# A change to a kernel

A Trainium2 kernel in Tile for eight cores. Each change is traced through the code before it is run; then its result is given, and at the end why.

## The inputs

From the reference program:

~~~python
kernel_name = 'mk_decoder_preln_d1_seqx_r4_f9f6ab'
~~~

The reference program's inputs, by name, type and shape, before any split over the cores:

~~~text
x: bfloat16 [8, 256, 256]
ctx_1024: bfloat16 [8, 256, 256]
L0_attn_Wq: bfloat16 [256, 256]
L0_attn_bq: bfloat16 [256]
L0_attn_Wk: bfloat16 [256, 256]
L0_attn_bk: bfloat16 [256]
L0_attn_Wv: bfloat16 [256, 256]
L0_attn_bv: bfloat16 [256]
L0_attn_Wo: bfloat16 [256, 256]
L0_attn_bo: bfloat16 [256]
L0_xattn_Wq: bfloat16 [256, 256]
L0_xattn_Wk: bfloat16 [256, 256]
L0_xattn_Wv: bfloat16 [256, 256]
L0_xattn_Wfc: bfloat16 [256, 256]
L0_ffn_gamma: bfloat16 [256]
L0_ffn_beta: bfloat16 [256]
L0_ffn_Wg: bfloat16 [8, 256]
L0_ffn_W1: bfloat16 [8, 256, 1024]
L0_ffn_b1: bfloat16 [8, 1024]
L0_ffn_W2: bfloat16 [8, 1024, 256]
L0_ffn_b2: bfloat16 [8, 256]
~~~

## The kernel

This version passes the check below. Lines that stand in the diff are not repeated here, as marked.

~~~python
import numpy as np
import ml_dtypes
# ... lines 3 to 9 stand in the diff
OP = mybir.AluOpType
AX = mybir.AxisListType
ET = mybir.EngineType
P = 128
EPS = 1e-5
W = 256
def input_shard_spec():
    ax = ("core_a", "core_b", "hbm")
# ... lines 18 to 24 stand in the diff
    cb_[:, 0:128] = np.eye(128)
    cb_[:, 128:256] = np.kron(np.eye(8), np.ones((16, 16)))
# ... lines 27 to 98 stand in the diff
            V.memset(t[:], float(val))
# ... lines 100 to 232 stand in the diff
            V.scalar_tensor_tensor(prod[:, t, :], pc[t][:, 0:256], rk[:, t:t + 1], vv[:], OP.mult, OP.mult)
        pkv = bank()
        for m in range(2):
            for t in range(2):
# ... lines 237 to 282 stand in the diff
            for m in range(2):
# ... lines 284 to 319 stand in the diff
        V.tensor_scalar(ve1[:], pvar[:, 0:2], 1.0 / 256, EPS, OP.mult, OP.add)
# ... lines 321 to 455 stand in the diff
            for b in range(4):
                ph = bank(F32, [P, 2, W])
                T.matmul(d2(ph[:], "pe", e), b1t[:, e, :], d2(fsel[:, 2 * b:2 * b + 2, :], "pe", e), start=True, stop=False, skip_group_check=True)
                for j in range(2):
                    f = 2 * b + j
                    for k in range(2):
                        T.matmul(d1(ph[:, j, :], "pe", e), w1[e][:, k, f * P:(f + 1) * P], d1(xg[:, k, :], "pe", e), start=False, stop=(k == 1), skip_group_check=True)
                S.activation(d2(hh[:, 2 * b:2 * b + 2, :], "act", e), d2(ph[:], "act", e), AF.Gelu_apprx_tanh)
            return hh
        def l2(e, hh):
            py = bank(F32, [P, 2, W])
            for d in range(2):
# ... lines 468 to 505 stand in the diff
~~~

## The check

Each version is built for the chip and then run in the instruction-level simulator with its race detector on. The run must end, and the outputs must be finite and agree with the reference within bounds. A version can fail by a data race, a semaphore race, a deadlock, NaN or inf, wrong values, a read of memory that it has not written, or a refusal by the build. The simulator fills memory that was never written with NaN and refuses most reads of bytes that still belong to an earlier tile. Tile gives a tile its slot at its first write; tiles of one tag take their slots in the order in which the code first writes them, while other ready work may be reordered; a deadlock over slots is found when the kernel is built.

## Change 1, to the kernel above

~~~diff
--- before.py
+++ after.py
@@ -3,7 +3,6 @@
 from concourse import bass, mybir
 F32 = mybir.dt.float32
 BF = mybir.dt.bfloat16
-F16 = mybir.dt.float16
 I32 = mybir.dt.int32
 U32 = mybir.dt.uint32
 AF = mybir.ActivationFunctionType
@@ -18,7 +17,13 @@
     return {"x": (ax, None, None), "ctx_1024": (ax, None, None)}
 def kernel(tc, ins, outs):
     nc = tc.nc
-    out = outs[0]
+    with (
+        tc.sbuf_pool(name="sb", bufs=1) as sb,
+        tc.sbuf_pool(name="rot", bufs=4) as rot,
+        tc.psum_pool(name="ps", bufs=7) as ps,
+    ):
+        body(tc, nc, ins, outs[0], sb, rot, ps)
+def body(tc, nc, ins, out, sb, rot, ps):
     V, S, G, T, SY = nc.vector, nc.scalar, nc.gpsimd, nc.tensor, nc.sync
     g = lambda n: ins["L0_" + n]
     cb_ = np.zeros((P, 392), np.float32)
@@ -27,72 +32,49 @@
     cb_[:, 256:264] = np.kron(np.eye(8), np.ones((16, 1)))
     cb_[:, 264:392] = np.triu(np.ones((128, 128)), 1)
     cdram = nc.inline_tensor(cb_.astype(ml_dtypes.bfloat16), name="consts_bf")
-    sel_ = np.zeros((P, 8, W), np.float32)
-    for f in range(8):
-        sel_[f, f, :] = 1.0
-    seldram = nc.inline_tensor(sel_[:8].reshape(8, 8 * W).astype(ml_dtypes.bfloat16), name="consts_sel")
-    iodram = nc.inline_tensor(np.tile(np.arange(512, dtype=np.float16), (P, 1)), name="consts_io")
-    with (
-        tc.sbuf_pool(name="sb", bufs=1) as sb,
-        tc.sbuf_pool(name="rot", bufs=4) as rot,
-        tc.psum_pool(name="ps", bufs=7) as ps,
-    ):
-        def bank(dt=F32, shape=None):
-            return ps.tile(shape or [P, 512], dt, name="bank", tag="bank")
-        S.preload_act_table_set("natural_log_exp_and_others")
-        def ld(eng, name, shape, src, dt=BF):
-            t = sb.tile(shape, dt, name=name)
-            eng.dma_start(out=t[:], in_=src)
-            return t
-        nat = lambda ap: ap.rearrange("(t p) d -> p t d", p=P)
-        row = lambda ap: ap.rearrange("(o d) -> o d", o=1)
+    iodram = nc.inline_tensor(np.tile(np.arange(1, W + 1), (P, 1)).astype(ml_dtypes.bfloat16), name="consts_io")
+    def bank(dt=F32, shape=None):
+        return ps.tile(shape or [P, 512], dt, name="bank", tag="bank")
+    def ld(eng, name, shape, src, dt=BF):
+        t = sb.tile(shape, dt, name=name)
+        eng.dma_start(out=t[:], in_=src)
+        return t
+    nat = lambda ap: ap.rearrange("(t p) d -> p t d", p=P)
+    row = lambda ap: ap.rearrange("(o d) -> o d", o=1)
+    S.preload_act_table_set("natural_log_exp_and_others")
+    with tc.manual_schedule():
         xs = ld(SY, "xs", [P, 2, 256], nat(ins["x"][0, :, :]))
         cst = ld(S, "cst", [P, 392], cdram[:, :])
         ident, ltri = cst[:, 0:128], cst[:, 264:392]
         wk_n = ld(SY, "wk_n", [P, 2, 256], nat(g("attn_Wk")[:, :]))
         wq_n = ld(SY, "wq_n", [P, 2, 256], nat(g("attn_Wq")[:, :]))
         wv_n = ld(SY, "wv_n", [P, 2, 256], nat(g("attn_Wv")[:, :]))
+        cx = ld(SY, "cx", [P, 2, 256], nat(ins["ctx_1024"][0, :, :]))
         wo_n = ld(SY, "wo_n", [P, 2, 256], nat(g("attn_Wo")[:, :]))
-        cx = ld(SY, "cx", [P, 2, 256], nat(ins["ctx_1024"][0, :, :]))
         wkv = sb.tile([P, 2, 2, 256], BF, name="wkv")
         SY.dma_start(out=wkv[:, :, 0, :], in_=nat(g("xattn_Wk")[:, :]))
         SY.dma_start(out=wkv[:, :, 1, :], in_=nat(g("xattn_Wv")[:, :]))
         qm = sb.tile([P, 2, 2, 256], BF, name="qm")
         SY.dma_start(out=qm[:, :, 0, :], in_=nat(g("xattn_Wq")[:, :]))
         wfc = ld(SY, "wfc", [P, 2, 256], nat(g("xattn_Wfc")[:, :]))
-        brow = sb.tile([P, 3, 256], BF, name="brow")
-        V.memset(brow[:], 0.0)
-        vec = sb.tile([P, P], BF, name="vec")
-        V.memset(vec[:], 0.0)
-        wgn = sb.tile([P, 256], BF, name="wgn")
-        V.memset(wgn[:], 0.0)
-        for i, n in enumerate(["attn_bk", "attn_bv", "attn_bq"]):
+        iota = ld(SY, "iota", [P, W], iodram[:, :])
+        brow = sb.tile([1, 4, 256], BF, name="brow")
+        for i, n in enumerate(["attn_bk", "attn_bq", "attn_bv", "attn_bo"]):
             G.dma_start(out=brow[0:1, i, :], in_=row(g(n)[:]))
-        bob = ld(G, "bob", [P, 256], row(g("attn_bo")[:]).partition_broadcast(P))
-        G.dma_start(out=wgn[0:8, :], in_=g("ffn_Wg")[:, :])
-        gab = ld(G, "gab", [8, 256], row(g("ffn_gamma")[:]).partition_broadcast(8))
-        beb = ld(G, "beb", [8, 256], row(g("ffn_beta")[:]).partition_broadcast(8))
-        b2n = sb.tile([P, 256], BF, name="b2n")
-        V.memset(b2n[:], 0.0)
-        G.dma_start(out=b2n[0:8, :], in_=g("ffn_b2")[:, :])
-        G.dma_start(out=vec[16:18, :], in_=g("ffn_gamma")[:].rearrange("(t p) -> t p", p=P))
-        G.dma_start(out=vec[18:20, :], in_=g("ffn_beta")[:].rearrange("(t p) -> t p", p=P))
-        iota = ld(G, "iota", [P, 512], iodram[:, :], F16)
-        fsel = sb.tile([P, 8, W], BF, name="fsel")
-        G.memset(fsel[:], 0.0)
-        G.dma_start(out=fsel[0:8, :, :], in_=seldram[:, :].rearrange("p (f w) -> p f w", f=8))
-        b1t = sb.tile([P, 8, P], BF, name="b1t")
-        G.memset(b1t[:], 0.0)
-        G.dma_start(out=b1t[0:8, :, :], in_=g("ffn_b1")[:, :].rearrange("e (k f) -> k e f", f=P))
+        vin = sb.tile([10, 256], BF, name="vin")
+        G.dma_start(out=vin[0:8, :], in_=g("ffn_Wg")[:, :])
+        G.dma_start(out=vin[8:9, :], in_=row(g("ffn_gamma")[:]))
+        G.dma_start(out=vin[9:10, :], in_=row(g("ffn_beta")[:]))
+        b1t = sb.tile([8, 8, P], BF, name="b1t")
+        G.dma_start(out=b1t[:], in_=g("ffn_b1")[:, :].rearrange("e (k f) -> k e f", f=P))
+        b2n = sb.tile([8, 256], BF, name="b2n")
+        G.dma_start(out=b2n[:], in_=g("ffn_b2")[:, :])
         w1 = [sb.tile([P, 2, 1024], BF, name=f"w1_{e}") for e in range(8)]
         w2 = [sb.tile([P, 8, 256], BF, name=f"w2_{e}") for e in range(8)]
         for e in range(8):
             SY.dma_start(out=w1[e][:], in_=g("ffn_W1")[e, :, :].rearrange("(k p) f -> p k f", p=P))
             SY.dma_start(out=w2[e][:], in_=g("ffn_W2")[e, :, :].rearrange("(k p) d -> p k d", p=P))
-        one_row = sb.tile([P, 256], BF, name="one_row")
-        V.memset(one_row[:], 0.0)
-        V.memset(one_row[0:1, :], 1.0)
-        ones = sb.tile([P, 128], BF, name="ones")
+        ones = sb.tile([P, 512], BF, name="ones")
         V.memset(ones[:], 1.0)
         def cb(name, val):
             t = sb.tile([P, 1], F32, name=name)
@@ -100,133 +82,161 @@
             return t[:]
         LN16 = float(0.5 * np.log(65536.0))
         c_eps, c_eps10, c_ln16 = cb("c_eps", EPS), cb("c_eps10", 1e-10 / 1.00001), cb("c_ln16", LN16)
-        def transp(dst, src, eng):
-            pt = bank(BF, [P, 2, 256])
-            for t in range(2):
+        def warm(n):
+            pw = bank()
+            for _ in range(n):
+                T.matmul(pw[:], ones[:, 0:P], ones[:], start=True, stop=True)
+        def transp(src, ts=(0, 1), pt=None):
+            pt = pt or bank(BF, [P, 2, 256])
+            for t in ts:
                 for k in range(2):
                     T.transpose(pt[:, k, t * P:(t + 1) * P], src[:, t, k * P:(k + 1) * P], ident)
-            if dst is not None:
-                eng(dst, pt[:])
             return pt
         def rsq(dst, src, bias, tag):
             l = rot.tile(list(src.shape), F32, name="l", tag="rsq" + tag)
             S.activation(l[:], src, AF.Ln, bias=bias)
             S.activation(dst, l[:], AF.Exp, scale=-0.5)
+        def T2(name, w=256, dt=BF):
+            return sb.tile([P, 2, w], dt, name=name)
+        warm(7)
         mv = sb.tile([P, 2, 2], F32, name="mv")
         rstd = sb.tile([P, 2], F32, name="rstd")
-        h = sb.tile([P, 2, 256], BF, name="h")
+        h, hT, xc = T2("h"), T2("hT"), T2("xc")
+        sts = []
         for t in range(2):
             st = rot.tile([P, 6], F32, name="st")
             V.bn_stats(st[:], xs[:, t, :])
-            V.bn_aggr(mv[:, t, :], st[:])
+            sts.append(st)
+        for t in range(2):
+            V.bn_aggr(mv[:, t, :], sts[t][:])
         rsq(rstd[:], mv[:, :, 1], c_eps, "a")
+        wkT, wqT, wvT, woT, wocT = T2("wkT"), T2("wqT"), T2("wvT"), T2("woT"), T2("wocT")
+        pt = transp(wk_n)
+        S.copy(wkT[:], pt[:])
+        pt = transp(wq_n)
+        S.copy(wqT[:], pt[:])
         for t in range(2):
             V.tensor_scalar(h[:, t, :], xs[:, t, :], mv[:, t, 0:1], rstd[:, t:t + 1], OP.subtract, OP.mult)
-        hT = sb.tile([P, 2, 256], BF, name="hT")
-        transp(hT[:], h[:], V.tensor_copy)
-        wkT = sb.tile([P, 2, 256], BF, name="wkT")
-        wvT = sb.tile([P, 2, 256], BF, name="wvT")
-        wqT = sb.tile([P, 2, 256], BF, name="wqT")
-        woT = sb.tile([P, 2, 256], BF, name="woT")
-        wocT = sb.tile([P, 2, 256], BF, name="wocT")
-        transp(wkT[:], wk_n[:], S.copy)
-        transp(wqT[:], wq_n[:], S.copy)
-        transp(wvT[:], wv_n[:], V.tensor_copy)
-        pwo = transp(woT[:], wo_n[:], S.copy)
+        ph_ = bank(BF, [P, 2, 256])
+        for t in range(2):
+            transp(h, (t,), ph_)
+            V.tensor_copy(hT[:, :, t * P:(t + 1) * P], ph_[:, :, t * P:(t + 1) * P])
+        for t in range(2):
+            G.tensor_scalar(xc[:, t, :], xs[:, t, :], mv[:, t, 0:1], None, OP.subtract)
+        pt = transp(wv_n)
+        V.tensor_copy(wvT[:], pt[:])
+        ks, vs, qT = T2("ks"), T2("vs"), T2("qT")
+        pk = [bank() for _ in range(2)]
+        pq = bank(F32, [P, 2, 256])
+        o1 = ones[0:1, 0:P]
+        for t in range(2):
+            T.matmul(pk[t][:, 0:256], o1, brow[:, 0, :], start=True, stop=False)
+            for k in range(2):
+                T.matmul(pk[t][:, 0:256], hT[:, k, t * P:(t + 1) * P], wkT[:, k, :], start=False, stop=(k == 1))
+        for m in range(2):
+            T.matmul(pq[:, m, :], brow[:, 1, m * P:(m + 1) * P], ones[0:1, 0:256], start=True, stop=False)
+            for k in range(2):
+                T.matmul(pq[:, m, :], wqT[:, k, m * P:(m + 1) * P], hT[:, k, :], start=False, stop=(k == 1))
+        e_ = T2("phi_e", dt=F32)
+        m_ = T2("phi_m", dt=F32)
+        for t in range(2):
+            V.tensor_scalar(m_[:, t, :], pk[t][:, 0:256], 0.0, None, OP.min)
+            S.activation(e_[:, t, :], m_[:, t, :], AF.Exp)
+        eq, rq = T2("eq", dt=F32), T2("rq", dt=F32)
+        S.activation(rq[:], pq[:], AF.Relu, scale=-1.0)
+        S.activation(eq[:], rq[:], AF.Exp, scale=-1.0)
+        pv = bank(F32, [P, 2, 256])
+        for t in range(2):
+            T.matmul(pv[:, t, :], o1, brow[:, 2, :], start=True, stop=False)
+            for k in range(2):
+                T.matmul(pv[:, t, :], hT[:, k, t * P:(t + 1) * P], wvT[:, k, :], start=False, stop=(k == 1))
+        for t in range(2):
+            V.scalar_tensor_tensor(ks[:, t, :], pk[t][:, 0:256], 1.0, e_[:, t, :], OP.add, OP.max)
+        V.tensor_copy(vs[:], pv[:])
+        cT = T2("cT")
+        ptc = transp(cx)
+        V.tensor_copy(cT[:], ptc[:])
+        pto = transp(wo_n)
         pwm = bank()
         for k in range(2):
             for c in range(2):
                 T.matmul(pwm[:, k:k + 1], wo_n[:, c, k * P:(k + 1) * P], ones[:, 0:1], start=(c == 0), stop=(c == 1))
+        kvm = sb.tile([P, 2, 136], BF, name="kvm")
+        pzs = []
+        for m in range(2):
+            pz = bank()
+            for t in range(2):
+                T.matmul(pz[:, 0:128], ks[:, t, m * P:(m + 1) * P], vs[:, t, m * P:(m + 1) * P], start=(t == 0), stop=(t == 1))
+            for t in range(2):
+                T.matmul(pz[:, 128:136], ks[:, t, m * P:(m + 1) * P], ones[:, 0:8], start=(t == 0), stop=(t == 1))
+            pzs.append(pz)
+        V.scalar_tensor_tensor(qT[:], pq[:], 1.0, eq[:], OP.add, OP.max)
+        for m in range(2):
+            V.tensor_tensor(kvm[:, m, :], pzs[m][:, 0:136], cst[:, 128:264], OP.mult)
+        S.copy(woT[:], pto[:])
         wom = sb.tile([P, 2], F32, name="wom")
-        V.tensor_scalar(wom[:], pwm[:, 0:2], 1.0 / 256, None, OP.mult)
-        for k in range(2):
-            V.tensor_scalar(wocT[:, k, :], woT[:, k, :], wom[:, k:k + 1], None, OP.subtract)
-        mb = sb.tile([P, 1], F32, name="mb")
-        jb = sb.tile([P, 256], F32, name="jb")
-        S.activation(jb[:], bob[:], AF.Copy, scale=1.0 / 256, accum_out=mb[:])
-        mm = sb.tile([P, 2], F32, name="mm")
-        V.tensor_scalar(mm[:], mv[:, :, 0], mb[:, 0:1], None, OP.add)
-        xc = sb.tile([P, 2, 256], BF, name="xc")
-        for t in range(2):
-            V.scalar_tensor_tensor(xc[:, t, :], xs[:, t, :], mm[:, t:t + 1], bob[:], OP.subtract, OP.add)
-        xbc = sb.tile([P, 2, 256], F32, name="xbc")
-        for t in range(2):
-            G.tensor_tensor(xbc[:, t, :], xs[:, t, :], bob[:], OP.add)
-            G.tensor_tensor(xbc[:, t, :], xbc[:, t, :], cx[:, t, :], OP.add)
-        ks = sb.tile([P, 2, 256], BF, name="ks")
-        vs = sb.tile([P, 2, 256], BF, name="vs")
-        qT = sb.tile([P, 2, 256], BF, name="qT")
-        pk = [bank() for _ in range(2)]
-        pq = bank(F32, [P, 2, 256])
-        for t in range(2):
-            T.matmul(pk[t][:, 0:256], one_row[:, 0:P], brow[:, 0, :], start=True, stop=False)
-            for k in range(2):
-                T.matmul(pk[t][:, 0:256], hT[:, k, t * P:(t + 1) * P], wkT[:, k, :], start=False, stop=(k == 1))
-        for m in range(2):
-            T.matmul(pq[:, m, :], brow[:, 2, m * P:(m + 1) * P], one_row[:, 0:256], start=True, stop=False)
-            for k in range(2):
-                T.matmul(pq[:, m, :], wqT[:, k, m * P:(m + 1) * P], hT[:, k, :], start=False, stop=(k == 1))
-        for t in range(2):
-            e = rot.tile([P, 256], F32, name="phi_e")
-            m_ = rot.tile([P, 256], F32, name="phi_m")
-            V.tensor_scalar(m_[:], pk[t][:, 0:256], 0.0, None, OP.min)
-            S.activation(e[:], m_[:], AF.Exp)
-            V.scalar_tensor_tensor(ks[:, t, :], pk[t][:, 0:256], 1.0, e[:], OP.add, OP.max)
-        for t in range(2):
-            T.matmul(pk[t][:, 256:512], one_row[:, 0:P], brow[:, 1, :], start=True, stop=False)
-            for k in range(2):
-                T.matmul(pk[t][:, 256:512], hT[:, k, t * P:(t + 1) * P], wvT[:, k, :], start=False, stop=(k == 1))
-        eq = sb.tile([P, 2, 256], F32, name="eq")
-        rq = sb.tile([P, 2, 256], F32, name="rq")
-        S.activation(rq[:], pq[:], AF.Relu, scale=-1.0)
-        S.activation(eq[:], rq[:], AF.Exp, scale=-1.0)
-        V.scalar_tensor_tensor(qT[:], pq[:], 1.0, eq[:], OP.add, OP.max)
-        for t in range(2):
-            S.copy(vs[:, t, :], pk[t][:, 256:512])
-        kvm = sb.tile([P, 2, 136], BF, name="kvm")
-        for m in range(2):
-            pz = bank()
-            for t in range(2):
-                T.matmul(pz[:, 0:128], ks[:, t, m * P:(m + 1) * P], vs[:, t, m * P:(m + 1) * P], start=(t == 0), stop=(t == 1))
-            for t in range(2):
-                T.matmul(pz[:, 128:136], ks[:, t, m * P:(m + 1) * P], ones[:, 0:8], start=(t == 0), stop=(t == 1))
-            V.tensor_tensor(kvm[:, m, :], pz[:, 0:136], cst[:, 128:264], OP.mult)
-        o = sb.tile([P, 2, 256], BF, name="o")
-        oT = sb.tile([P, 2, 256], BF, name="oT")
+        S.mul(wom[:], pwm[:, 0:2], 1.0 / 256)
+        for k in range(2):
+            G.tensor_scalar(wocT[:, k, :], woT[:, k, :], wom[:, k:k + 1], None, OP.subtract)
+        boc = sb.tile([1, 256], BF, name="boc")
+        bom = sb.tile([1, 2], F32, name="bom")
+        junkb = sb.tile([1, 256], F32, name="junkb")
+        S.activation(junkb[:], brow[:, 3, :], AF.Copy, scale=1.0 / 256, accum_out=bom[:, 0:1])
+        G.tensor_scalar(boc[:], brow[:, 3, :], bom[:, 0:1], None, OP.subtract)
+        pc = [bank() for _ in range(2)]
+        for k in range(2):
+            T.matmul(pc[0][:], cT[:, k, 0:P], wkv[:, k, :, :].rearrange("p a b -> p (a b)"), start=(k == 0), stop=(k == 1))
+        o, oT = T2("o"), T2("oT")
         po_ = bank(BF, [P, 2, 256])
+        pns = []
         for t in range(2):
             pn = bank()
             pnv = pn[:, 0:272].rearrange("p (m c) -> p m c", m=2)
             for m in range(2):
                 T.matmul(pnv[:, m, :], qT[:, m, t * P:(t + 1) * P], kvm[:, m, :], start=True, stop=True)
+            pns.append(pnv)
+        for k in range(2):
+            T.matmul(pc[1][:], cT[:, k, P:2 * P], wkv[:, k, :, :].rearrange("p a b -> p (a b)"), start=(k == 0), stop=(k == 1))
+        rs = []
+        for t in range(2):
             r = rot.tile([P, 2, 8], F32, name="rden")
-            V.tensor_scalar(r[:], pnv[:, :, 128:136], 1e-6, None, OP.add)
+            V.tensor_scalar(r[:], pns[t][:, :, 128:136], 1e-6, None, OP.add)
+            rs.append(r)
+        r2s = []
+        for t in range(2):
             r2 = rot.tile([P, 2, 8], F32, name="rden2")
-            V.reciprocal(r2[:], r[:])
+            V.reciprocal(r2[:], rs[t][:])
+            r2s.append(r2)
+        nk = sb.tile([P, 2], F32, name="nk")
+        rk = sb.tile([P, 2], F32, name="rk")
+        for t in range(2):
             for m in range(2):
                 V.tensor_tensor(
                     o[:, t, m * P:(m + 1) * P].rearrange("p (h e) -> p h e", e=16),
-                    pnv[:, m, 0:128].rearrange("p (h e) -> p h e", e=16),
-                    r2[:, m, :].unsqueeze(2).to_broadcast([P, 8, 16]),
+                    pns[t][:, m, 0:128].rearrange("p (h e) -> p h e", e=16),
+                    r2s[t][:, m, :].unsqueeze(2).to_broadcast([P, 8, 16]),
                     OP.mult,
                 )
-            for m in range(2):
-                T.transpose(po_[:, m, t * P:(t + 1) * P], o[:, t, m * P:(m + 1) * P], ident)
-            S.copy(oT[:, :, t * P:(t + 1) * P], po_[:, :, t * P:(t + 1) * P])
-        cT = sb.tile([P, 2, 256], BF, name="cT")
-        transp(cT[:], cx[:], V.tensor_copy)
-        prod = sb.tile([P, 2, 256], BF, name="prod")
-        nk = sb.tile([P, 2], F32, name="nk")
-        rk = sb.tile([P, 2], F32, name="rk")
-        pc = [bank() for _ in range(2)]
-        for t in range(2):
-            for k in range(2):
-                T.matmul(pc[t][:], cT[:, k, t * P:(t + 1) * P], wkv[:, k, :, :].rearrange("p a b -> p (a b)"), start=(k == 0), stop=(k == 1))
             junk = rot.tile([P, 256], F32, name="junk")
             S.activation(junk[:], pc[t][:, 0:256], AF.Square, accum_out=nk[:, t:t + 1])
+            transp(o, (t,), po_)
+            V.tensor_copy(oT[:, :, t * P:(t + 1) * P], po_[:, :, t * P:(t + 1) * P])
+        xT, xsq = T2("x1cT"), T2("xsq")
+        pxs = []
+        for c in range(2):
+            px = bank()
+            for t in range(2):
+                T.matmul(px[:, t * P:(t + 1) * P], xc[:, t, c * P:(c + 1) * P], ident, start=(t == 0), stop=False, skip_group_check=True)
+            T.matmul(px[:, 0:256], boc[:, c * P:(c + 1) * P], ones[0:1, 0:256], start=False, stop=False, skip_group_check=True)
+            for m in range(2):
+                T.matmul(px[:, 0:256], wocT[:, m, c * P:(c + 1) * P], oT[:, m, :], start=False, stop=(m == 1), skip_group_check=True)
+            pxs.append(px)
+        V.tensor_copy(xT[:, 0, :], pxs[0][:, 0:256])
+        S.copy(xT[:, 1, :], pxs[1][:, 0:256])
         V.tensor_scalar(nk[:], nk[:], 1e-24, None, OP.max)
         S.activation(nk[:], nk[:], AF.Ln, scale=65536.0)
         S.activation(rk[:], nk[:], AF.Exp, scale=-0.5, bias=c_ln16)
+        prod = T2("prod")
         for t in range(2):
             vv = rot.tile([P, 256], F32, name="vv")
             S.copy(vv[:], pc[t][:, 256:512])
@@ -237,46 +247,47 @@
                 T.matmul(pkv[:, m:m + 1], prod[:, t, m * P:(m + 1) * P], ones[:, 0:1], start=(t == 0), stop=(t == 1))
         kvc = sb.tile([P, 2], F32, name="kvc")
         V.tensor_copy(kvc[:], pkv[:, 0:2])
-        gc = sb.tile([P, 256], F32, name="gc")
-        gs = sb.tile([P, 2], F32, name="gs")
-        V.memset(gs[:], 0.0)
-        ghl = sb.tile([P, 2, 256], BF, name="ghl")
-        G.memset(ghl[:], 0.0)
-        V.scalar_tensor_tensor(gc[0:8, :], wgn[0:8, :], float(1.00001 ** -0.5), gab[:], OP.mult, OP.mult, accum_out=gs[0:8, 0:1])
-        V.tensor_scalar(gs[0:8, 0:1], gs[0:8, 0:1], 1.0 / 256, None, OP.mult)
-        V.tensor_scalar(gc[0:8, :], gc[0:8, :], gs[0:8, 0:1], None, OP.subtract)
-        V.tensor_copy(ghl[0:8, 0, :], gc[0:8, :])
-        V.tensor_tensor(ghl[0:8, 1, :], gc[0:8, :], ghl[0:8, 0, :], OP.subtract)
-        jb2 = sb.tile([P, 256], F32, name="jb2")
-        V.scalar_tensor_tensor(jb2[0:8, :], wgn[0:8, :], 1.0, beb[:], OP.mult, OP.mult, accum_out=gs[0:8, 1:2])
-        dg = sb.tile([P, 8], F32, name="dg")
-        V.memset(dg[:], 0.0)
-        V.tensor_scalar(dg[0:8, :], cst[0:8, 0:8], gs[0:8, 1:2], None, OP.mult)
+        wfs = sb.tile([P, 2, 264], BF, name="wfs")
+        for m in range(2):
+            V.tensor_scalar(wfs[:, m, 0:256], wfc[:, m, :], kvc[:, m:m + 1], None, OP.mult)
+        pvi = bank()
+        for k in range(2):
+            T.matmul(pvi[:, k * 10:k * 10 + 10], vin[:, k * P:(k + 1) * P], ident[0:10, 0:10], start=True, stop=True)
+        cols = sb.tile([P, 2, 10], F32, name="cols")
+        V.tensor_copy(cols[:], pvi[:, 0:20].rearrange("p (k e) -> p k e", k=2))
+        gam = sb.tile([P, 2], F32, name="gam")
+        V.tensor_scalar(gam[:], cols[:, :, 8], float(1.00001 ** -0.5), None, OP.mult)
+        bet = cols[:, :, 9]
+        gb = sb.tile([P, 2, 16], F32, name="gb")
+        for k in range(2):
+            V.tensor_scalar(gb[:, k, 0:8], cols[:, k, 0:8], gam[:, k:k + 1], None, OP.mult)
+            V.tensor_scalar(gb[:, k, 8:16], cols[:, k, 0:8], cols[:, k, 9:10], None, OP.mult)
         onef = sb.tile([P, P], F32, name="onef")
-        G.memset(onef[:], 1.0)
-        pg = bank(BF, [P, 2, 2, P])
-        for j in range(2):
-            for k in range(2):
-                T.transpose(pg[:, j, k, :], ghl[:, j, k * P:(k + 1) * P], ident)
+        V.memset(onef[:], 1.0)
+        pgs = bank()
+        for k in range(2):
+            T.matmul(pgs[:, 0:16], onef[:], gb[:, k, :], start=(k == 0), stop=(k == 1))
+        gsb = sb.tile([P, 16], F32, name="gsb")
+        V.tensor_copy(gsb[:], pgs[:, 0:16])
+        cbias = gsb[:, 8:16]
+        gcen = sb.tile([P, 2, 8], F32, name="gcen")
         gT = sb.tile([P, 2, 2, 8], BF, name="gT")
-        V.tensor_copy(gT[:], pg[:, :, :, 0:8])
-        pcb = bank()
-        T.matmul(pcb[:, 0:8], onef[:], dg[:], start=True, stop=True)
-        cbias = sb.tile([P, 8], F32, name="cbias")
-        V.tensor_copy(cbias[:], pcb[:, 0:8])
-        wfT = sb.tile([P, 2, 256], BF, name="wfT")
-        transp(wfT[:], wfc[:], S.copy)
+        for k in range(2):
+            V.scalar_tensor_tensor(gcen[:, k, :], gsb[:, 0:8], -1.0 / 256, gb[:, k, 0:8], OP.mult, OP.add)
+        V.tensor_copy(gT[:, 0, :, :], gcen[:])
+        V.tensor_tensor(gT[:, 1, :, :], gcen[:], gT[:, 0, :, :], OP.subtract)
+        wfT, wxqT = T2("wfT"), T2("wxqT")
+        pt = transp(wfc)
+        V.tensor_copy(wfT[:], pt[:])
+        pt = transp(qm[:, :, 0, :])
+        S.copy(wxqT[:], pt[:])
         pfg = bank()
         for m in range(2):
             for j in range(2):
                 for k in range(2):
                     T.matmul(pfg[:, m * 8:m * 8 + 8], wfT[:, k, m * P:(m + 1) * P], gT[:, j, k, :], start=(j + k == 0), stop=(j + k == 2))
-        wfs = sb.tile([P, 2, 264], BF, name="wfs")
-        for m in range(2):
-            V.tensor_scalar(wfs[:, m, 0:256], wfc[:, m, :], kvc[:, m:m + 1], None, OP.mult)
+        for m in range(2):
             V.tensor_scalar(wfs[:, m, 256:264], pfg[:, m * 8:m * 8 + 8], kvc[:, m:m + 1], None, OP.mult)
-        wxqT = sb.tile([P, 2, 256], BF, name="wxqT")
-        transp(wxqT[:], qm[:, :, 0, :], S.copy)
         mg = sb.tile([P, 2, 8], BF, name="mg")
         for c in range(2):
             pm = bank()
@@ -284,36 +295,21 @@
                 T.matmul(pm[:, 0:264], wxqT[:, m, c * P:(c + 1) * P], wfs[:, m, :], start=(m == 0), stop=(m == 1))
             S.copy(qm[:, c, 1, :], pm[:, 0:256])
             V.tensor_copy(mg[:, c, :], pm[:, 256:264])
-        pv = bank(BF, [P, P])
-        T.transpose(pv[:], vec[:], ident)
-        cols = sb.tile([P, 20], F32, name="cols")
-        V.tensor_copy(cols[:], pv[:, 0:20])
-        io8 = sb.tile([P, 8], F32, name="io8")
-        V.tensor_copy(io8[:], iota[:, 0:8])
-        gam = sb.tile([P, 2], F32, name="gam")
-        V.tensor_scalar(gam[:], cols[:, 16:18], float(1.00001 ** -0.5), None, OP.mult)
-        bet = cols[:, 18:20]
-        xT = sb.tile([P, 2, 256], BF, name="x1cT")
-        xsq = sb.tile([P, 2, 256], BF, name="xsq")
-        for c in range(2):
-            px = bank()
-            for t in range(2):
-                T.matmul(px[:, t * P:(t + 1) * P], xc[:, t, c * P:(c + 1) * P], ident, start=(t == 0), stop=False, skip_group_check=True)
-            for m in range(2):
-                T.matmul(px[:, 0:256], wocT[:, m, c * P:(c + 1) * P], oT[:, m, :], start=False, stop=(m == 1), skip_group_check=True)
-            (V.tensor_copy if c == 0 else S.copy)(xT[:, c, :], px[:, 0:256])
         for c in range(2):
             V.tensor_tensor(xsq[:, c, :], xT[:, c, :], xT[:, c, :], OP.mult)
-        y1 = sb.tile([P, 2, 256], F32, name="y1")
-        for t in range(2):
-            pa = bank()
-            for m in range(2):
-                T.matmul(pa[:, 0:256], oT[:, m, t * P:(t + 1) * P], woT[:, m, :], start=(m == 0), stop=(m == 1))
-            V.tensor_tensor(y1[:, t, :], pa[:, 0:256], xbc[:, t, :], OP.add)
         pvar = bank()
         for t in range(2):
             for c in range(2):
                 T.matmul(pvar[:, t:t + 1], xsq[:, c, t * P:(t + 1) * P], ones[:, 0:1], start=(c == 0), stop=(c == 1))
+        pa = bank(F32, [P, 2, 256])
+        for t in range(2):
+            T.matmul(pa[:, t, :], ident, xs[:, t, :], start=(t == 0), stop=False, skip_group_check=True)
+            T.matmul(pa[:, t, :], ident, cx[:, t, :], start=False, stop=False, skip_group_check=True)
+            T.matmul(pa[:, t, :], o1, brow[:, 3, :], start=False, stop=False, skip_group_check=True)
+            for m in range(2):
+                T.matmul(pa[:, t, :], oT[:, m, t * P:(t + 1) * P], woT[:, m, :], start=False, stop=(m == 1), skip_group_check=True)
+        y1 = T2("y1", dt=F32)
+        S.copy(y1[:], pa[:])
         ve1 = sb.tile([P, 2], F32, name="ve1")
         iv1 = sb.tile([P, 2], F32, name="iv1")
         lb1 = sb.tile([P, 2], F32, name="lb1")
@@ -321,135 +317,134 @@
         V.reciprocal(iv1[:], ve1[:])
         S.activation(lb1[:], ve1[:], AF.Ln)
         V.tensor_scalar(lb1[:], lb1[:], -0.5, LN16, OP.mult, OP.add)
-        x2 = sb.tile([P, 2, 256], F32, name="x2")
+        x2 = T2("x2", dt=F32)
+        z = T2("z")
         mv2 = sb.tile([P, 2, 2], F32, name="mv2")
         nq = sb.tile([P, 2], F32, name="nq")
         rn = sb.tile([P, 2], F32, name="rn")
-        z = sb.tile([P, 2, 256], BF, name="z")
         s2 = sb.tile([P, 2], F32, name="s2")
-        lg = sb.tile([P, 2, 8], F32, name="lg")
-        r0 = sb.tile([P, 2, 8], F32, name="r0")
+        lg = T2("lg", 8, F32)
+        r0 = T2("r0", 8, F32)
+        prs, pos_ = [], []
         for t in range(2):
             po = bank()
-            pr = bank()
+            tt = slice(t * P, (t + 1) * P)
+            for c in range(2):
+                T.matmul(po[:], xT[:, c, tt], qm[:, c, :, :].rearrange("p a b -> p (a b)"), start=(c == 0), stop=(c == 1))
+            pos_.append(po)
+        pr = bank(F32, [P, 2, 16])
+        for t in range(2):
             tt = slice(t * P, (t + 1) * P)
             for j in range(2):
                 for k in range(2):
-                    T.matmul(pr[:, 0:8], cT[:, k, tt], gT[:, j, k, :], start=(j + k == 0), stop=False)
-            for c in range(2):
-                T.matmul(po[:], xT[:, c, tt], qm[:, c, :, :].rearrange("p a b -> p (a b)"), start=(c == 0), stop=(c == 1))
+                    T.matmul(pr[:, t, 0:8], cT[:, k, tt], gT[:, j, k, :], start=(j + k == 0), stop=False)
             for j in range(2):
                 for k in range(2):
-                    T.matmul(pr[:, 0:8], xT[:, k, tt], gT[:, j, k, :], start=False, stop=(j + k == 2))
+                    T.matmul(pr[:, t, 0:8], xT[:, k, tt], gT[:, j, k, :], start=False, stop=(j + k == 2))
             for k in range(2):
-                T.matmul(pr[:, 8:16], xT[:, k, tt], mg[:, k, :], start=(k == 0), stop=(k == 1))
-            V.tensor_copy(r0[:, t, :], pr[:, 0:8])
+                T.matmul(pr[:, t, 8:16], xT[:, k, tt], mg[:, k, :], start=(k == 0), stop=(k == 1))
+        for t in range(2):
             junk = rot.tile([P, 256], F32, name="junk")
-            S.activation(junk[:], po[:, 0:256], AF.Square, accum_out=nq[:, t:t + 1])
-            V.tensor_scalar(nq[:, t:t + 1], nq[:, t:t + 1], iv1[:, t:t + 1], 1e-24, OP.mult, OP.max)
-            S.activation(rn[:, t:t + 1], nq[:, t:t + 1], AF.Ln, scale=65536.0)
+            S.activation(junk[:], pos_[t][:, 0:256], AF.Square, accum_out=nq[:, t:t + 1])
+        V.tensor_copy(r0[:], pr[:, :, 0:8])
+        V.tensor_tensor(nq[:], nq[:], iv1[:], OP.mult)
+        V.tensor_scalar(nq[:], nq[:], 1e-24, None, OP.max)
+        S.activation(rn[:], nq[:], AF.Ln, scale=65536.0)
+        for t in range(2):
             S.activation(rn[:, t:t + 1], rn[:, t:t + 1], AF.Exp, scale=-0.5, bias=lb1[:, t:t + 1])
-            V.scalar_tensor_tensor(x2[:, t, :], po[:, 256:512], rn[:, t:t + 1], y1[:, t, :], OP.mult, OP.add)
-            V.scalar_tensor_tensor(r0[:, t, :], pr[:, 8:16], rn[:, t:t + 1], r0[:, t, :], OP.mult, OP.add)
+        sts = []
+        for t in range(2):
+            V.scalar_tensor_tensor(x2[:, t, :], pos_[t][:, 256:512], rn[:, t:t + 1], y1[:, t, :], OP.mult, OP.add)
+            V.scalar_tensor_tensor(r0[:, t, :], pr[:, t, 8:16], rn[:, t:t + 1], r0[:, t, :], OP.mult, OP.add)
             st = rot.tile([P, 6], F32, name="st")
             V.bn_stats(st[:], x2[:, t, :])
-            V.bn_aggr(mv2[:, t, :], st[:])
-            rsq(s2[:, t:t + 1], mv2[:, t, 1:2], c_eps10, "b")
-            V.scalar_tensor_tensor(lg[:, t, :], r0[:, t, :], s2[:, t:t + 1], cbias[:], OP.mult, OP.add)
-            V.tensor_scalar(z[:, t, :], x2[:, t, :], mv2[:, t, 0:1], s2[:, t:t + 1], OP.subtract, OP.mult)
-        mx = sb.tile([P, 2, 8], F32, name="mx")
-        ix = sb.tile([P, 2, 8], U32, name="ix")
+            sts.append(st)
+        for t in range(2):
+            V.bn_aggr(mv2[:, t, :], sts[t][:])
+        rsq(s2[:], mv2[:, :, 1], c_eps10, "b")
+        s3 = sb.tile([P, 2], F32, name="s3")
+        rsq(s3[:], mv2[:, :, 1], c_eps, "c")
+        mx = T2("mx", 8, F32)
+        ix = T2("ix", 8, U32)
+        for t in range(2):
+            V.scalar_tensor_tensor(lg[:, t, :], r0[:, t, :], s2[:, t:t + 1], cbias, OP.mult, OP.add)
         for t in range(2):
             V.max(mx[:, t, :], lg[:, t, :])
+        for t in range(2):
             V.max_index(ix[:, t, :], mx[:, t, :], lg[:, t, :])
+        io8 = sb.tile([P, 8], F32, name="io8")
+        V.tensor_scalar(io8[:], iota[:, 0:8], -1.0, None, OP.add)
         io8b = io8[:].unsqueeze(1).to_broadcast([P, 2, 8])
         oh = sb.tile([P, 2, 2, 8], F32, name="oh")
         for j in range(2):
             V.tensor_tensor(oh[:, j, :, :], io8b, ix[:, :, j:j + 1].to_broadcast([P, 2, 8]), OP.is_equal)
-        sel = sb.tile([P, 2, 8], BF, name="sel")
+        sel = T2("sel", 8)
         V.tensor_tensor(sel[:], oh[:, 0, :, :], oh[:, 1, :, :], OP.add)
         pp = bank(F32, [P, 64])
-        for t in range(2):
-            T.matmul(pp[:, 16:24], ones[:], sel[:, t, :], start=(t == 0), stop=(t == 1))
         T.matmul(pp[:, 0:8], ltri, sel[:, 0, :], start=True, stop=True)
         T.matmul(pp[:, 8:16], ltri, sel[:, 1, :], start=True, stop=False)
-        T.matmul(pp[:, 8:16], ones[:], sel[:, 0, :], start=False, stop=True)
+        T.matmul(pp[:, 8:16], ones[:, 0:P], sel[:, 0, :], start=False, stop=True)
+        for t in range(2):
+            T.matmul(pp[:, 16:24], ones[:, 0:P], sel[:, t, :], start=(t == 0), stop=(t == 1))
+        for t in range(2):
+            V.tensor_scalar(z[:, t, :], x2[:, t, :], mv2[:, t, 0:1], s2[:, t:t + 1], OP.subtract, OP.mult)
+        pos = T2("pos", 8, F32)
+        V.scalar_tensor_tensor(pos[:], pp[:, 0:16].rearrange("p (t e) -> p t e", t=2), 1.0, sel[:], OP.add, OP.mult)
         ci = sb.tile([1, 8], I32, name="ci")
         V.tensor_scalar(ci[0:1, :], pp[0:1, 16:24], 1.0, None, OP.max)
-        pos = sb.tile([P, 2, 8], F32, name="pos")
-        V.scalar_tensor_tensor(pos[:], pp[:, 0:16].rearrange("p (t e) -> p t e", t=2), 1.0, sel[:], OP.add, OP.mult)
         WHY = "sums of 0/1 selections of this core's 256 tokens"
         engs = {"pe": (T, ET.PE), "act": (S, ET.Activation), "dve": (V, ET.DVE)}
         r1, r2 = {}, {}
-        for key, (eng, et) in engs.items():
+        def load_counts(key):
+            eng, et = engs[key]
+            k1, kw, k2 = eng.to_reg(1), eng.to_reg(W), eng.to_reg(2)
             _, cnt = nc.values_load_multi_w_load_instructions(ci[0:1, :], engines=[et], min_val=1, max_val=256, skip_runtime_bounds_check_because=WHY)
             for e in range(8):
                 r1[key, e], r2[key, e] = eng.shape_register(e), eng.shape_register(8 + e)
-                eng.move_shape([r1[key, e], r2[key, e]], [[(1, cnt[e])], [(1, cnt[e]), (W, 2)]])
+            u = [(k1, k1)] * 3
+            for e in range(0, 8, 2):
+                eng.move_shape(
+                    [r1[key, e], r2[key, e], r1[key, e + 1], r2[key, e + 1]],
+                    [s for c in (cnt[e], cnt[e + 1]) for s in ([(k1, c)] + u, [(k1, c), (kw, k2)] + u[:2])],
+                )
         def d1(ap, key, e):
             return ap.shape_from_register(r1[key, e])
         def d2(ap, key, e):
             return ap.shape_from_register(r2[key, e])
-        nm = sb.tile([P, 2], F32, name="nm")
-        ex = sb.tile([P, 2, 8], F32, name="ex")
-        ssum = sb.tile([P, 2], F32, name="ssum")
-        dn = sb.tile([P, 2], F32, name="dn")
-        gt = sb.tile([P, 2, 2], F32, name="gt")
-        gate = sb.tile([P, 2, P], BF, name="gate")
-        gatef = sb.tile([P, 2, 8], F32, name="gatef")
-        gT2 = sb.tile([P, 2, P], BF, name="gT2")
-        G.memset(gate[:], 0.0)
-        def gates():
-            V.tensor_scalar(nm[:], mx[:, :, 0], -1.0, None, OP.mult)
-            for t in range(2):
-                S.activation(ex[:, t, :], mx[:, t, :], AF.Exp, bias=nm[:, t:t + 1], accum_out=ssum[:, t:t + 1])
-            V.scalar_tensor_tensor(dn[:], ssum[:], 1e-9, ex[:, :, 1], OP.mult, OP.add)
-            V.tensor_scalar(dn[:], dn[:], 1.0, None, OP.add)
-            V.reciprocal(gt[:, 0, :], dn[:])
-            V.tensor_tensor(gt[:, 1, :], gt[:, 0, :], ex[:, :, 1], OP.mult)
-            for t in range(2):
-                V.tensor_scalar(gatef[:, t, :], oh[:, 0, t, :], gt[:, 0, t:t + 1], None, OP.mult)
-                V.scalar_tensor_tensor(gatef[:, t, :], oh[:, 1, t, :], gt[:, 1, t:t + 1], gatef[:, t, :], OP.mult, OP.add)
-            V.tensor_copy(gate[:, :, 0:8], gatef[:])
-            pt = bank(BF, [P, 2, P])
-            for t in range(2):
-                T.transpose(pt[:, t, :], gate[:, t, :], ident)
-            V.tensor_copy(gT2[:], pt[:])
-            for t in range(2):
-                T.matmul(acc[:, t, :], gT2[:, t, :], b2n[:], start=(t == 0), stop=False, skip_group_check=True)
-        s3 = sb.tile([P, 2], F32, name="s3")
-        res = sb.tile([P, 2, 256], F32, name="res")
-        def residual():
-            rsq(s3[:], mv2[:, :, 1], c_eps, "c")
-            for t in range(2):
-                tmp = rot.tile([P, 256], F32, name="tmp")
-                G.tensor_scalar(tmp[:], x2[:, t, :], mv2[:, t, 0:1], s3[:, t:t + 1], OP.subtract, OP.mult)
-                G.tensor_tensor(res[:, t, :], x2[:, t, :], tmp[:], OP.add)
-        ye = [sb.tile([P, 2, W], BF, name=f"ye{i}") for i in range(2)]
+        ye = [T2(f"ye{i}", W) for i in range(2)]
         for y in ye:
             G.memset(y[:], 0.0)
+        fsel = sb.tile([8, 8, W], BF, name="fsel")
+        G.tensor_copy(fsel[:], ident[0:8, 0:8].unsqueeze(2).to_broadcast([8, 8, W]))
         acc = ps.tile([P, 2, 256], F32, name="acc", tag="acc", bufs=1)
-        def gather(e):
+        def onehot(e):
             pm_ = rot.tile([P, 2, W], BF, name="pm", bufs=2)
             for t in range(2):
-                V.tensor_scalar(pm_[:, t, :], iota[:, 1:W + 1], pos[:, t, e:e + 1], None, OP.is_equal)
+                V.tensor_scalar(pm_[:, t, :], iota[:], pos[:, t, e:e + 1], None, OP.is_equal)
+            return pm_
+        def gather_mm(e, pm_):
             px = bank(F32, [P, 2, W])
-            xg = rot.tile([P, 2, W], BF, name="xg", bufs=2)
             for k in range(2):
                 for t in range(2):
                     T.matmul(d1(px[:, k, :], "pe", e), z[:, t, k * P:(k + 1) * P], d1(pm_[:, t, :], "pe", e), start=(t == 0), stop=(t == 1))
+            return px
+        def gather_ev(e, px):
+            xg = rot.tile([P, 2, W], BF, name="xg", bufs=2)
+            for k in range(2):
                 V.tensor_scalar(d1(xg[:, k, :], "dve", e), d1(px[:, k, :], "dve", e), gam[:, k:k + 1], bet[:, k:k + 1], OP.mult, OP.add)
             return xg
-        def scat(e):
+        def scat_w(e):
             pw = rot.tile([P, 2, W], BF, name="pw", bufs=2)
             for t in range(2):
-                V.tensor_scalar(pw[:, t, :], iota[:, 1:W + 1], pos[:, t, e:e + 1], gatef[:, t, e:e + 1], OP.is_equal, OP.mult)
+                G.tensor_scalar(pw[:, t, :], iota[:], pos[:, t, e:e + 1], gatef[:, t, e:e + 1], OP.is_equal, OP.mult)
+            return pw
+        def scat_t(e, pw):
             pt = bank(BF, [P, 2, 2, P])
             for j in range(2):
                 for t in range(2):
                     T.transpose(pt[:, j, t, :], pw[:, t, j * P:(j + 1) * P], ident)
             gs_ = rot.tile([P, 2, 2, P], BF, name="gs_", bufs=2)
-            V.tensor_copy(gs_[:], pt[:])
+            S.copy(gs_[:], pt[:])
             return gs_
         def l1(e, xg):
             hh = rot.tile([P, 8, W], BF, name="hh", bufs=2)
@@ -468,38 +463,80 @@
                 for f in range(8):
                     T.matmul(d1(py[:, d, :], "pe", e), w2[e][:, f, d * P:(d + 1) * P], d1(hh[:, f, :], "pe", e), start=(f == 0), stop=(f == 7))
             V.tensor_copy(d2(ye[e % 2][:], "dve", e), d2(py[:], "dve", e))
-        def back(e, gs_):
+        def back_t(e):
             pt = bank(BF, [P, 2, 256])
             for j in range(2):
                 for d in range(2):
                     T.transpose(pt[:, j, d * P:(d + 1) * P], ye[e % 2][:, d, j * P:(j + 1) * P], ident)
             ys = rot.tile([P, 2, 256], BF, name="ys", bufs=2)
             V.tensor_copy(ys[:], pt[:])
+            return ys
+        def back_mm(e, ys, gs_):
             for t in range(2):
                 for j in range(2):
                     T.matmul(acc[:, t, :], gs_[:, j, t, :], ys[:, j, :], start=False, stop=(e == 7 and j == 1), skip_group_check=True)
-        xg = gather(0)
-        gates()
-        residual()
-        gs_ = scat(0)
+        pm0 = onehot(0)
+        nm = sb.tile([P, 2], F32, name="nm")
+        ex = T2("ex", 8, F32)
+        ssum = sb.tile([P, 2], F32, name="ssum")
+        dn = sb.tile([P, 2], F32, name="dn")
+        gt = sb.tile([P, 2, 2], F32, name="gt")
+        gate = T2("gate", 8)
+        gatef = T2("gatef", 8, F32)
+        V.tensor_scalar(nm[:], mx[:, :, 0], -1.0, None, OP.mult)
+        for t in range(2):
+            S.activation(ex[:, t, :], mx[:, t, :], AF.Exp, bias=nm[:, t:t + 1], accum_out=ssum[:, t:t + 1])
+        for key in engs:
+            load_counts(key)
+        px = gather_mm(0, pm0)
+        xg = gather_ev(0, px)
+        pm1 = onehot(1)
+        px = gather_mm(1, pm1)
+        V.scalar_tensor_tensor(dn[:], ssum[:], 1e-9, ex[:, :, 1], OP.mult, OP.add)
+        V.tensor_scalar(dn[:], dn[:], 1.0, None, OP.add)
+        V.reciprocal(gt[:, 0, :], dn[:])
+        V.tensor_tensor(gt[:, 1, :], gt[:, 0, :], ex[:, :, 1], OP.mult)
+        for t in range(2):
+            V.tensor_scalar(gatef[:, t, :], oh[:, 0, t, :], gt[:, 0, t:t + 1], None, OP.mult)
+            V.scalar_tensor_tensor(gatef[:, t, :], oh[:, 1, t, :], gt[:, 1, t:t + 1], gatef[:, t, :], OP.mult, OP.add)
+        V.tensor_copy(gate[:], gatef[:])
+        res = T2("res", dt=F32)
+        a3 = sb.tile([P, 2], F32, name="a3")
+        c3 = sb.tile([P, 2], F32, name="c3")
+        V.tensor_scalar(a3[:], s3[:], 1.0, None, OP.add)
+        V.tensor_tensor(c3[:], s3[:], mv2[:, :, 0], OP.mult)
+        pw = scat_w(0)
+        for t in range(2):
+            G.tensor_scalar(res[:, t, :], x2[:, t, :], a3[:, t:t + 1], c3[:, t:t + 1], OP.mult, OP.subtract)
         prev = None
         for e in range(8):
             hh = l1(e, xg)
+            if e == 0:
+                gT2 = sb.tile([8, 2, P], BF, name="gT2")
+                pgt = bank(F32, [8, 2, P])
+                for t in range(2):
+                    T.matmul(pgt[:, t, :], gate[:, t, :], ident, start=True, stop=True)
+                V.tensor_copy(gT2[:], pgt[:])
+                for t in range(2):
+                    T.matmul(acc[:, t, :], gT2[:, t, :], b2n[:], start=(t == 0), stop=False, skip_group_check=True)
+            gs_ = scat_t(e, pw)
+            if e < 7:
+                xg = gather_ev(e + 1, px)
+                pw = scat_w(e + 1)
+            if e < 6:
+                px = gather_mm(e + 2, onehot(e + 2))
             if prev is not None:
-                back(*prev)
-            cur = gs_
-            if e < 7:
-                xg, gs_ = gather(e + 1), scat(e + 1)
+                back_mm(*prev)
             l2(e, hh)
-            prev = (e, cur)
-        back(*prev)
-        fin = sb.tile([P, 2, 256], BF, name="fin")
+            prev = (e, back_t(e), gs_)
+        back_mm(*prev)
+        fin = T2("fin")
         for t in range(2):
             V.tensor_tensor(fin[:, t, :], acc[:, t, :], res[:, t, :], OP.add)
-        every = sb.tile([P, 8, 512], BF, name="every")
-        with tc.collective(replica_groups=[list(range(8))], shared_outs=[every[:]], sems=1) as cc:
-            (recv,) = cc.sems
-            cc.remote_dma_broadcast_einops(every[:], fin[:].rearrange("p t d -> p (t d)"), remote_sem=recv, repeat="R p f -> S p R f")
-            cc.wait_inc(recv, 16, acquire=[every[:]])
-        for b in range(8):
-            SY.dma_start(out=out[b, :, :].rearrange("(t p) d -> p t d", p=P), in_=every[:, b, :].rearrange("p (t d) -> p t d", t=2))
+    every = sb.tile([P, 8, 512], BF, name="every")
+    with tc.collective(replica_groups=[list(range(8))], shared_outs=[every[:]], sems=1) as cc:
+        (recv,) = cc.sems
+        cc.remote_dma_broadcast_einops(every[:], fin[:].rearrange("p t d -> p (t d)"), remote_sem=recv, repeat="R p f -> S p R f")
+        cc.wait_inc(recv, 16, acquire=[every[:]])
+    for b in range(8):
+        SY.dma_start(out=out[b, :, :].rearrange("(t p) d -> p t d", p=P), in_=every[:, b, :].rearrange("p (t d) -> p t d", t=2))
~~~

### Trace

1. Hunks in order.
 - Head: `F16` is dropped; the pools move to a wrapper; `body` starts.
 - Loads: everything computed runs under `tc.manual_schedule()`. `iota` becomes bf16 [P, 256] holding 1..256. `brow` is [1,4,256], `vin` [10,256], `b1t` [8,8,P], `b2n` [8,256]: the zero-padded rows go. `ones` widens to 512.
 - Attention: `warm(7)`, reordered transposes, biases through K=1 matmuls, `pv` in its own bank, `boc` replaces `bob`.
 - Gate weights: `pvi`, `gb`, `pgs`, `gcen`, `gT`; `pa` adds `xs`, `cx` and the bias on the PE.
 - Cross attention and router: one `pr` bank [P,2,16]; `io8` is `iota - 1`; counts load in `load_counts`; `fsel` is built on GpSimd.
 - Expert loop: software-pipelined `px`, `pw`, `ys`, `gs_`; `gT2` has 8 rows; the residual is refactored. The collective stays outside the manual block.

2. Does any removed padding leave unwritten bytes to be read? Bias matmul: `b1t[:, e, :]` and `fsel[:, 2*b:2*b+2, :]` both have 8 partitions, so K=8. `b1t` is filled whole by one DMA. `fsel` is filled whole by `G.tensor_copy(fsel[:], ident[0:8, 0:8].unsqueeze(2).to_broadcast([8, 8, W]))`, which gives fsel[k,f,w] = 1 where k = f, the old constant. `vin` rows 0–7, 8 and 9 are each written by a DMA, and the matmul uses `ident[0:10, 0:10]`. `brow[0:1, i, :]` is written for i = 0..3. Every K row is written before its reader.

3. Are the bias indices right after the list changed order? The list is bk, bq, bv, bo. `pk` uses 0, `pq` 1, `pv` 2, and `boc` and `pa` 3. They match.

4. Is bf16 enough for `iota`? It holds integers up to 256 = 2^8, exact with 8 significant bits. `pos` is 1-based after `1.0, sel, OP.add, OP.mult`, so unselected tokens hold 0 and match no entry. The old slice `iota[:, 1:W + 1]` was also 1..256. `io8` is 0..7. Values are the same.

5. `has_written` bits. In `px` for x1cT, t=0 has start=True and t=1 start=False: the Trainium skill's PSUM page states that the first clears the whole bank's bits in the written quadrants, so t=1 overwrites columns 128–255. `boc` over 0:256 and two `wocT` matmuls then add. `pa`: t=0 runs start, cx, bias, m=0, m=1 to its end, then t=1 follows with start=False; no open group is cut. `pr`: for each t, columns 0–7 take four `cT` and four `xT` matmuls, then 8–15 start; finished data is not erased by a bit clear. In `acc`, start occurs at e=0, t=0 only, before any `back_mm`. Nothing is lost.

6. Algebra of the new forms. `gb` holds Wg·gamma·c and Wg·beta; `onef` sums them over 128 partitions and k=0,1, giving 256-term sums on every partition. `gcen = gsb*(-1/256) + gb` is the centred weight, and the hi/lo split is `gT[:,0]`, `gT[:,1]`, indexed `gT[:, j, k, :]` by readers. `cbias` is `gsb[:, 8:16]`. Attention: `xc` now lacks the bias, but `boc` = bo − mean(bo) is added in `px`; `bom` is the accumulated Copy with scale 1/256. Residual: x2 + (x2−μ)s3 = x2(1+s3) − μ·s3, which is `a3`, `c3`. The relations hold.

7. Engine rules. GpSimd operands: `xc` from `xs`/`mv`, `wocT` from `woT`/`wom`, `boc`, `pw`, `res`, `fsel`. All are SBUF; none is PSUM. `pgt` is bank(F32,[8,2,P]) with lhsT `gate[:, t, :]` [128,8], rhs `ident` [128,128], output [8,128]. `warm` writes 512 fp32, one bank exactly, from `ones` already memset.

8. Can the seven `bank` slots run out in code order? Around attention: at `pz`, live tiles are `pq`, `pto`, `pwm`, `pz0`, `pz1`; pk and pv were consumed earlier in code. Later the first writes run `pc0`, `pn0`, `pn1`, `pc1`, `po_`, `px0`, `px1`; the `pn` tiles are read out before px, so at most five are live. Router: `pvar`, `pa`, `po0`, `po1`, `pr` are five. `acc` is the eighth bank.

9. Expert loop, e=0: px(1) is live; four `ph`, `pgt` and the `scat_t` bank come and go; `gather_ev(1, px)` reads px(1); then px(2) is written, then `py` and the `back_t` bank. e=1: four `ph`, then the `scat_t` bank, then `gather_ev(2, px)`. The `scat_t` bank is the seventh after px(2): py, back, four ph, pt. Would it demand px(2)'s slot while that slot's reader is behind it? Slots come from a free pool as tiles are released, not by fixed rotation, so any finished `ph` slot serves. A middle trip e=4 is identical; e=6 skips `gather_mm`, e=7 also `gather_ev`.

10. Rotating SBUF pairs. `gs_`(e) is written while `gs_`(e−1) waits for `back_mm(*prev)`: two live with bufs=2; `gs_`(e+1) follows that `back_mm`. `ys`(e−1) is read before `back_t(e)`. `pw`(e) is read by `scat_t` before `scat_w(e+1)`. `pm`(e+2) follows the use of `pm`(e). `xg`, `hh` have two each, consumed in code order. No cycle.

11. Are partial widths read past the count? `px`, `xg`, `hh`, `py` are touched through `d1`/`d2` only. `ye` is read in full by `back_t`, but `G.memset(y[:], 0.0)` filled it, and stale columns meet zero rows of `gs_`. The count is at least 1 by `OP.max`.

12. `move_shape` now takes register steps and four dims, `[(k1, c)] + u` and `[(k1, c), (kw, k2)] + u[:2]`: u pads with (1,1), so the walk equals the old one. The Trainium skill does not say whether this form is accepted; the printed values are consistent.

13. Ordering. Block entry removes reordering only; Tile's tracked dependencies still supply the semaphores. `ph_` and `po_` halves are written by T and read by V in one bank, which Tile serialises within a tensor. The collective keeps `wait_inc(recv, 16, acquire=[every[:]])` before the output DMAs.

14. Weighing: no fault followed to its end. The riskiest access is the `scat_t` bank ahead of `gather_ev(e + 1, px)`, closed by free-pool slots with at most a few live; the register-step shapes remain a builder uncertainty. The forecast is a pass.

Verdict before the run: it passes the check (chance of passing: 77 in 100).

### Result

The version was refused by the build.

~~~text
AssertionError: this matmul with shape_from_register operands is refused. Verified on hardware, with 128 partitions in rhs and in out at tile_position (0, 0): bf16 without a perf_mode; fp8 DoubleRow / DoubleRowSwInterleave without is_transpose. Got perf_mode=None, rhs dtype bfloat16, 8 partitions in rhs and 128 in out at (0, 0), is_transpose=false on TRN2
~~~

## Trying a fix

The message refuses a matmul with `shape_from_register` operands whose rhs has 8 partitions and whose out has 128. In `l1`, the bias matmul takes `d2(fsel[:, 2 * b:2 * b + 2, :], "pe", e)` as rhs and `d2(ph[:], "pe", e)` as out. The change cut `fsel` to `[8, 8, W]` and `b1t` to `[8, 8, P]`; both had P rows before. A repair that keeps the register shapes has to give the rhs 128 partitions and `b1t` as many, with rows 8 to 127 written and adding zero. `ident[:, 0:8]` already holds that pattern, so one wider copy fills `fsel`; `b1t` needs its zero fill back. The register-shaped matmuls of `gather_mm`, `l1` and `l2` otherwise have P rows on both sides. Among the matmuls, the 8-row `b2n` and `gT2`, the 10-row `vin` and the 1-row `brow` serve fixed-shape ones only.

~~~diff
--- before.py
+++ after.py
@@ -66,6 +66,7 @@
         G.dma_start(out=vin[8:9, :], in_=row(g("ffn_gamma")[:]))
         G.dma_start(out=vin[9:10, :], in_=row(g("ffn_beta")[:]))
-        b1t = sb.tile([8, 8, P], BF, name="b1t")
-        G.dma_start(out=b1t[:], in_=g("ffn_b1")[:, :].rearrange("e (k f) -> k e f", f=P))
+        b1t = sb.tile([P, 8, P], BF, name="b1t")
+        G.memset(b1t[:], 0.0)
+        G.dma_start(out=b1t[0:8, :, :], in_=g("ffn_b1")[:, :].rearrange("e (k f) -> k e f", f=P))
         b2n = sb.tile([8, 256], BF, name="b2n")
         G.dma_start(out=b2n[:], in_=g("ffn_b2")[:, :])
@@ -415,6 +416,6 @@
         for y in ye:
             G.memset(y[:], 0.0)
-        fsel = sb.tile([8, 8, W], BF, name="fsel")
-        G.tensor_copy(fsel[:], ident[0:8, 0:8].unsqueeze(2).to_broadcast([8, 8, W]))
+        fsel = sb.tile([P, 8, W], BF, name="fsel")
+        G.tensor_copy(fsel[:], ident[:, 0:8].unsqueeze(2).to_broadcast([P, 8, W]))
         acc = ps.tile([P, 2, 256], F32, name="acc", tag="acc", bufs=1)
         def onehot(e):
~~~

Both operands get 128 written partitions; rows 8 to 127 are zero on both sides, so the sum stays the bias. The bytes per partition are unchanged, 4096 for `fsel` and 2048 for `b1t`, and the DMA into rows 0 to 7 follows the tracked memset. The build stopped in the first `l1`, so the later expert loop and its seven `bank` slots are still untested; at most a few are live at once. A pass is likelier than not. Chance of passing: 80 in 100.

The patched version passed the check.

The pass confirms that 128-partition operands satisfy the build, that the later expert loop finds its seven `bank` slots, and that outputs agree with the reference; the patched version was not run on a chip. The patch cures the fault. It gives up the trimmed height of `b1t` and `fsel` and adds one memset; the change's other trims stay. Neither hunk was tested alone.

## Why change 1 failed

The deciding rule comes from the message: this form of bf16 matmul with register-shaped operands is accepted with full-height rhs and out only. The same matmul line stands in the starting kernel. There `fsel` and `b1t` were declared with P rows and zeroed by `G.memset` before their DMAs filled rows 0 to 7, so the line met the rule.

On a chip. The build refuses this version, so no program exists and nothing reaches a chip.

The trace in hindsight. Step 2 reached the very operands, wrote "both have 8 partitions, so K=8", and asked whether unwritten bytes were read. It never asked whether the contraction height is free when an operand's shape comes from a register. Step 7 checked engines and memories but did not set the `d1`/`d2` matmuls side by side. Step 14's forecast of a pass was therefore false.

The starting kernel held a warning: it padded `fsel` and `b1t` to P with memsets, and every other register-shaped matmul has 128 rows in rhs. The exact rule appears in the message alone.

Step 12 put the builder's doubt on `move_shape`; the patched version leaves that line alone and passes. Step 8's bound of five also holds around the px tiles: `vv` and `prod` read `pc[t]` after them, so `pc0`, `pc1`, `px0` and `px1` overlap, which is four, and `po_` and the pn tiles are read out before them.

To carry over. When a change trims zero-padded rows from a matmul operand, check whether that matmul takes its shape from a register: here the builder accepts the bf16 form only with 128 partitions in rhs and in out at (0, 0).
